# Four-layer graph neural network on 2048 nodes with a dense adjacency

A Trainium2 kernel in raw Bass, and a series of changes to it. Each change is traced through the code, then its result is given.

The kernel holds 2048 nodes as 16 tiles of 128 rows and runs four layers: masked attention, edge attention joined with a gated neighbour sum, a graph convolution, and a final convolution stack with two hidden projections. Each engine has its own program, and the programs are joined only by counting semaphores. Most operands are split into a `HI` and a `LO` part, so that three tensor-engine products, or two against the adjacency, stand for one precise product; mostly the scalar engine or the Pool makes the high parts and the vector engine the low ones. The eight banks of `ps` and the slots of `em`, `fill`, `es`, `agg` and `xb` are reused, and counts such as `e_read`, `p_lo`, `s_kept`, `z_ready` and `agg_lo` say when each may be written again.

## The inputs

The reference program's inputs, by name, type and shape:

~~~text
x: float32 [2048, 256]
adj: float32 [2048, 2048]
L0_gnn_weight: float32 [256, 256]
L0_gnn_bias: float32 [256]
L0_gnn_node_w: float32 [256, 1]
L0_gnn_edge_w: float32 [256, 256]
L1_gnn_W_sa: float32 [256, 256]
L1_gnn_a_sa: float32 [1, 512]
L1_gnn_W_gcnb: float32 [256, 256]
L1_gnn_b_gcnb: float32 [256]
L1_gnn_Wa: float32 [1, 512]
L1_gnn_ba: float32 [1]
L1_gnn_Wb: float32 [1, 512]
L1_gnn_bb: float32 [1]
L2_gnn_weight: float32 [256, 256]
L3_gnn_W1: float32 [256, 512]
L3_gnn_b1: float32 [512]
L3_gnn_W2: float32 [512, 512]
L3_gnn_b2: float32 [512]
L3_gnn_W3: float32 [512, 256]
L3_gnn_b3: float32 [256]
~~~

## The kernel

This version passes the check below. Parts that the changes do not touch are left out, as marked.

~~~python
from contextlib import ExitStack
import numpy as np
import concourse.bass as bass
from concourse import mybir
F32 = mybir.dt.float32
F32R = mybir.dt.float32r
BF16 = mybir.dt.bfloat16
F16 = mybir.dt.float16
ALU = mybir.AluOpType
ACT = mybir.ActivationFunctionType
AX_X = mybir.AxisListType.X
RMAX = bass.bass_isa.ReduceOp.max
RADD = bass.bass_isa.ReduceOp.add
HI, LO = 0, 1
class Chain:
    def __init__(self, eng, sem):
        self.eng, self.sem, self.base, self.n = eng, sem, 0, 0
    def link(self, ins):
        ins.then_inc(self.sem, 1)
        self.n += 1
        self.eng.wait_ge(self.sem, self.base + self.n)
    def enter(self, i, per_round):
# ... lines 23 to 30 left out
def pause(eng, turns):
    eng.sem_inc(turns, 1)
def tile(tensor, t):
    return tensor[:, bass.ds(t, 1), :].rearrange("p a d -> p (a d)")
def build(nc, x_in, adj_in, w0_in, b0_in, node_in, edge_in, wsa_in, asa_in, wg_in, bg_in,
          wa_in, ba_in, wb_in, bb_in, wl2_in, W1_in, b1_in, W2_in, b2_in, W3_in, b3_in, out):
    N, D = x_in.shape
    HID = W1_in.shape[1]
    P = 128
    T = N // P
    KD = D // P
    KH = HID // P
    CB = 512
    B = N // CB
    TB = CB // P
    HALF = N // 2
    BIG = 2.0 ** 53
    FAR = 1.0e38
    EPS = 1e-5
    SLOPE = 0.01
    XS = 2048.0
    TOP = 16384.0
    RE = 6
    DEEP = RE // 2
    AB = 4
    ROOMED = (4, 5)
    PRODUCTS, BOUND, SPLIT = 6, 8, 9
    PAIRS = T // 2
    G_BANK = (6, 7, 4, 5)
    AGG_TILES = (4, 3, 3, 2, 2, 2)
    AHEAD = 3
    STORED = T - TB
    ORDER = [t for k in range(TB) for t in (STORED + k, 3 * k, 3 * k + 1, 3 * k + 2)]
    ROW_BANK = (2, 3, 0, 1)
    P0 = [(what, b, f) for what, b in (("turn", 0), ("turn", 1), ("h", 0), ("turn", 2), ("h", 1), ("turn", 3), ("h", 2),
                                       ("h", 3)) for f in range(KD)]
    P0_SUP = len(P0)
    P0_GROUPS = P0_SUP + T
    TURNS, GROUP, KEPT = T // 2, 4 * KD * P, 3
    LATER_LOADED = {10: 4}
    PLACES = 75
    SUMMED = {t: t - 2 if t < TB - 1 else t - 3 for t in range(2, T) if t != TB - 1}
    HIGH_ROUND = {T - 4: range(0, 2), T - 3: range(2, 6), T - 2: range(6, 10)}
    TURN_BANK = (4, 5, 6, 6, 6, 7, 6, 6)
    AGG_EARLY = 8
    AGG_FIRST = (2, 2, 1, 1, 1, 1)
    assert HID == CB and N == 2 * 8 * P
    def kept_banks(t):
        return range(max(TB, t + 1) // TB, B) if t < T - 1 else ()
    def banks_kept(t, last):
        return sum(len(kept_banks(r)) for r in range(t)) + sum(c <= last for c in kept_banks(t))
    def kept_places():
# ... lines 83 to 91 left out
    KEPT_FIRST = kept_places()
    assert [KEPT_FIRST[0, c] for c in range(1, B)] == [TB * c - TB for c in range(1, B)]
    def kept_at(t, c):
        return KEPT_FIRST[t, c // TB] + c - max(c // TB * TB, t + 1)
    def adj_slot(t):
        return t if t < AB else AB + ROOMED.index(t) if t in ROOMED else (t - 2) % AB
    def adj_signals(t):
        return 16 * sum(adj_slot(r) == adj_slot(t) for r in range(t + 1))
    def w_tiles(w):
        return w.rearrange("(k p) n -> p k n", p=P)
    def vec_row(v):
        return v.rearrange("(a n) -> a n", a=1).to_broadcast([P, v.shape[0]])
    ctx = ExitStack()
    with ctx:
        def sb(stack, name, shape, dt=F32):
            return stack.enter_context(nc.sbuf_tensor(name, shape, dt))
        def pair(stack, name, shape, dt=F32R):
            return [sb(stack, name + n, shape, dt) for n in ("_hi", "_lo")]
        def sem(name):
            return ctx.enter_context(nc.semaphore(name))
# ... lines 112 to 148 left out
        ROOM_B = KD * (2 * D + 6)
# ... lines 150 to 160 left out
        ROW_AT = {t: t % 2 if t >= 2 * TB else 0 for t in range(TB, T)}
# ... lines 162 to 183 left out
        Z = sb(lay0, "Z", [P, T])
# ... lines 185 to 202 left out
        H = pair(lay1, "H", [P, T, D + 2])
# ... lines 204 to 228 left out
        F = sb(w3, "F", [P, T, D])
# ... lines 230 to 234 left out
        G = sb(lay23, "G", [P, T + AHEAD, HID])
        lay23.close()
        lay123.close()
        ps = ctx.enter_context(nc.psum_tensor("ps", [P, 8, CB], F32))
        def bank(n, cols=CB):
            return ps[:, n, 0:cols]
        def agg_bank(layer, b, f):
            return 4 + f + (2 * (b % 2) if layer else 0)
        def bank16(n):
            return ps[:, n, :].bitcast(F16)
# ... lines 245 to 249 left out
        def adj(b, jt):
            return adjT[:, bass.ds(b, 1), jt, :].rearrange("p a c -> p (a c)")
        def g16(t, part, c0=0, cols=HID):
            slot = t if t < STORED else t + AHEAD
            return G[:, slot, :].bitcast(F16)[:, part * HID + c0:part * HID + c0 + cols]
# ... lines 255 to 274 left out
        PT_landed = [sem(f"PT_landed{part}") for part in (HI, LO)]
        pv_mm, pv_read, xb_ready = sem("pv_mm"), sem("pv_read"), sem("xb_ready")
        y_normed = sem("y_normed")
        var_ready, rstd_ready = sem("var_ready"), sem("rstd_ready")
        turns = sem("turns")
        act_own, dve_own, pool_own = sem("act_own"), sem("dve_own"), sem("pool_own")
        l1_done, l2_done = sem("l1_done"), sem("l2_done")
        h1_done, h2_done = sem("h1_done"), sem("h2_done")
        conv_hi, conv_lo = sem("conv_hi"), sem("conv_lo")
        agg_mm, agg_hi, agg_lo = sem("agg_mm"), sem("agg_hi"), sem("agg_lo")
        wsmax_ready, wsmax_all, w16_ready = sem("wsmax_ready"), sem("wsmax_all"), sem("w16_ready")
        t16_mm, t16_read, sl_mm, sl_read = sem("t16_mm"), sem("t16_read"), sem("sl_mm"), sem("sl_read")
        ex_made = sem("ex_made")
        p1_mm, p1_hi, p1_lo, ex_ready = sem("p1_mm"), sem("p1_hi"), sem("p1_lo"), sem("ex_ready")
        w_exp, H_ready = sem("w_exp"), sem("H_ready")
        tm_ready, ef_ready, es_lo, e_used = sem("tm_ready"), sem("ef_ready"), sem("es_lo"), sem("e_used")
        g_mm, g_ev, gate_tanh, gate_ready = sem("g_mm"), sem("g_ev"), sem("gate_tanh"), sem("gate_ready")
        gated_ready, z_ready, sig_ready = sem("gated_ready"), sem("z_ready"), sem("sig_ready")
        dinv_ready, dsc_ready = sem("dinv_ready"), sem("dsc_ready")
# ... lines 294 to 302 left out
        CREDITS = {"act": ((h_f, 2), (r_copied, 2), (relu_ready, TB)), "dve": ((h_lo, 2), (r_maxed, 2), (y2_ready, 2))}
# ... lines 304 to 364 left out
        def _(pool):
# ... lines 366 to 374 left out
            def norm_factor(m, u):
                pool.wait_ge(var_ready, m + 1)
                own.link(nc.gpsimd.tensor_tensor(rstd[:, u, 0:1], mv[:, u, 1:2], epsc[:, :], ALU.add))
                nc.gpsimd.tensor_tensor(rstd[:, u, 1:2], rstd[:, u, 0:1], mhalf[:, 0:1], ALU.pow) \
                    .then_inc(rstd_ready, 1)
            def bias_x(t, u, used):
                wait_from(pool, used, t - 1)
                nc.gpsimd.tensor_tensor(xb[:, u, :], tile(x, t), brow[:, :], ALU.add).then_inc(xb_ready, 1)
            def place_row0():
                pool.wait_ge(s_kept, banks_kept(1, -1))
                pool.wait_ge(p0_mm, P0_GROUPS)
                for c in range(1, B):
                    nc.gpsimd.tensor_copy(kept[:, TB * c - TB:TB * c, :].rearrange("p a b -> p (a b)"),
                                          em[:, 1, c * CB:c * CB + CB]).then_inc(row0_placed, 1)
            def load_adj(t):
                slot = adj_slot(t)
                if t > ROOMED[-1]:
                    if t < 2 * AB + 2:
                        pool.wait_ge(adjT_landed[slot], 16)
                        pool.wait_ge(fill_ready, t - AB - 1)
                    else:
                        pool.wait_ge(fill_ready, t - AB + 1)
                nc.gpsimd.dma_start(adj_row(t), adj_in[t * P:(t + 1) * P, :]).then_inc(adj_landed[slot], 16)
            def load_weights():
                pool.wait_ge(fill_ready, ROOMED[-1] + 1)
                nc.gpsimd.dma_start(wsx[:, :, 0:D], w_tiles(wsa_in)).then_inc(wt1_landed, 16)
                nc.gpsimd.dma_start(arow, asa_in.to_broadcast([P, 2 * D])).then_inc(wt1_landed, 16)
                nc.gpsimd.dma_start(wgx[:, :, 0:D], w_tiles(wg_in)).then_inc(wt1_landed, 16)
                for g, w in enumerate((wa_in, wb_in)):
                    cols = w.rearrange("a (s k p) -> p s k a", s=2, p=P)
                    nc.gpsimd.dma_start(wgx[:, :, D + g:D + g + 1], cols[:, 0, :, :]).then_inc(wt1_landed, 16)
                    nc.gpsimd.dma_start(wsx[:, :, D + 2 + g:D + 3 + g], cols[:, 1, :, :]).then_inc(wt1_landed, 16)
            pool.wait_ge(x_first, 16)
            for c in range(B):
# ... lines 409 to 417 left out
            def load_later(t):
                k = ROW_AT[t]
                if t == TB:
                    pool.wait_ge(w16_ready, 1)
                elif rows_at(k, t) == 1:
                    pool.wait_ge(p1_mm, TURNS)
                    pool.wait_ge(w_ready, 2)
                else:
                    pool.wait_ge(row_turned[k], 16 * (rows_at(k, t) - 1))
                nc.gpsimd.dma_start(rowb[k], adj_in[t * P:(t + 1) * P, :]).then_inc(row_landed[k], 16)
            def conv_high(t):
                pool.wait_ge(y_normed, t + 1)
                nc.gpsimd.tensor_scalar(x16[:, 1 - HI, t, :], x[:, t, :], XS, None, ALU.mult).then_inc(conv_hi, 1)
            for t in range(T):
                norm_factor(t, t % 2)
                if t + 2 < T:
                    bias_x(t + 2, t % 2, pv_read)
                if t == 1:
                    load_weights()
                if 2 <= t < T - 2 * AB:
                    load_adj(t + 2 * AB)
                if t in LATER_LOADED:
                    load_later(LATER_LOADED[t])
                if t >= T - 3:
                    conv_high(t)
                if t == T - 3:
                    load_later(TB + 1)
            def own_tile(b, k):
                return adjT[:, b, b * TB + k, k * P:(k + 1) * P]
            def add_diagonal(b):
                pool.wait_ge(tm_ready, 2 * PAIRS * (b + 1))
                pool.wait_ge(agg_mm, KD * (b + 1))
                for k in range(TB):
                    nc.gpsimd.tensor_tensor(own_tile(b, k), own_tile(b, k), identb[:, :], ALU.add).then_inc(diag_added, 1)
            def take_diagonal(b):
                pool.wait_ge(agg_mm, KD * (B + b + 1))
                for k in range(TB):
                    nc.gpsimd.tensor_tensor(own_tile(b, k), own_tile(b, k), identb[:, :], ALU.subtract) \
# ... lines 456 to 500 left out
        def _(pe):
            mm = nc.tensor.matmul
            def project(to, s, cols, w, width, tiles=None):
                tiles = tiles or range(KD)
                for k in tiles:
                    for a, b in ((HI, HI), (HI, LO), (LO, HI)):
                        ins = mm(to, s[a][:, k, cols], w[b][:, k, 0:width],
                                 start=(k == 0 and (a, b) == (HI, HI)),
                                 stop=(k == tiles[-1] and a == LO))
                return ins
            pe.wait_ge(const_ready, 3)
            def group0(n):
                if n >= 4:
                    pe.wait_ge(p0_lo, n - 3)
                to = 4 + n % 4
                if n < P0_SUP:
                    what, b, f = P0[n]
                    if what == "turn":
                        for k in range(TB):
                            if k % 2 == 0:
                                pe.wait_ge(x_landed[b] if b or k else x_first, 16)
                            ins = nc.tensor.transpose(ps[:, to, k * P:(k + 1) * P],
                                                      x[:, b * TB + k, f * P:(f + 1) * P], ident[:, :])
                    else:
                        pe.wait_ge(we_ready, 1)
                        pe.wait_ge(p0_lo, P0.index(("turn", b, KD - 1)) + 1)
                        for k in range(KD):
                            for p, q in ((HI, HI), (HI, LO), (LO, HI)):
                                ins = mm(bank(to), wes[p][:, k, f * P:(f + 1) * P], xT0[q][:, k, b * CB:(b + 1) * CB],
                                         start=(k == 0 and (p, q) == (HI, HI)), stop=(k == KD - 1 and p == LO))
                else:
                    t = n - P0_SUP
                    pe.wait_ge(w_ready, 1)
                    ins = project(bank(to, D + 2), xT0, slice(t * P, (t + 1) * P), w0s, D + 2)
                ins.then_inc(p0_mm, 1)
# ... lines 536 to 610 left out
            def project16(g):
                if g == 0:
                    pe.wait_ge(w16_ready, 1)
                    pe.wait_ge(e_read, 2 * T)
                if g >= 2:
                    pe.wait_ge(p1_hi, 2 * g - 2)
                    pe.wait_ge(p1_lo, 2 * g - 2)
                    pe.wait_ge(ex_made, g - 1)
                pe.wait_ge(t16_read, g + 1)
                for t in (2 * g, 2 * g + 1):
                    for k in range(KD):
                        for p, q in ((HI, HI), (HI, LO), (LO, HI)):
                            ins = mm(bank(t % 4, D + 4), turned16(t, p, k), w16[:, q, k, :],
                                     start=(k == 0 and (p, q) == (HI, HI)), stop=(k == KD - 1 and p == LO))
                ins.then_inc(p1_mm, 1)
            def left_row(b):
                pe.wait_ge(ex_made, 2 * b + 2)
                if b == 0:
                    pe.wait_ge(t16_read, 6)
                if b == 2:
                    pe.wait_ge(t16_read, TURNS)
                if b % 2:
                    pe.wait_ge(sl_read, (b + 1) // 2)
                for k in range(TB):
                    ins = nc.tensor.transpose(ps[:, 6 if b == 2 else 7, k * P:(k + 1) * P],
                                              ex[:, b * TB + k, 1:2].to_broadcast([P, P]), ident[:, :])
                ins.then_inc(sl_mm, 1)
            def aggregate_tiles(layer, b, f, jts):
                for jt in jts:
                    if jt == 0:
                        n = layer * B + b
                        if n == B + 1:
                            pe.wait_ge(g_ev, B * TB)
                        else:
                            wait_from(pe, agg_lo, (n - 1 if n <= B else n - 2) * KD + f + 1)
                    if f == 0 and isinstance(b, int) and b == 0:
                        pe.wait_ge(conv_lo, layer * T + jt + 1)
                    for part in (HI, LO):
                        ins = mm(bank(agg_bank(layer, b, f)), x16[:, 1 - part, jt, f * P:(f + 1) * P],
                                 adj(b, jt), start=(jt == 0 and part == HI),
                                 stop=(jt == T - 1 and part == LO))
                    if jt == T - 1:
                        ins.then_inc(agg_mm, 1)
            def aggregate(layer, b, f):
                aggregate_tiles(layer, b, f, range(T))
            def agg_early(*jts):
                for jt in jts:
                    if jt == 0:
                        pe.wait_ge(t16_read, 2)
                        for k in range(AB):
                            pe.wait_ge(adjT_landed[k], 16)
                    for f in range(KD):
                        aggregate_tiles(0, 0, f, (jt,))
# ... lines 664 to 671 left out
                turn16(g + 1)
                if g > 1:
                    project16(g)
                agg_early(g - 1)
                if g == 4:
                    left_row(0)
            project16(TURNS - 1)
            agg_early(TURNS - 2, TURNS - 1)
            left_row(1)
            def attend(b, pair):
                pe.wait_ge(es_lo, b * PAIRS + pair + 1)
                for jt in (2 * pair, 2 * pair + 1):
                    for k in range(TB):
                        if jt == 0 and b:
                            pe.wait_ge(z_ready, (b - 1) * TB + k + 1)
                        for p, q in ((HI, HI), (HI, LO), (LO, HI)):
                            ins = mm(bank(k, D + 2), es[p][:, (b * T + jt) % RE, k * P:(k + 1) * P], H[q][:, jt, :],
                                     start=(jt == 0 and (p, q) == (HI, HI)), stop=(jt == T - 1 and p == LO))
                ins.then_inc(e_used, 1)
            def neighbours(b):
                pe.wait_ge(agg_lo, (b + 1) * KD)
                for k in range(TB):
                    project(bank(G_BANK[k], D + 2), agg, slice(k * P, (k + 1) * P), wgs, D + 2).then_inc(g_mm, 1)
            def block1(b):
                first, tiles = (0, AGG_TILES) if b else (AGG_EARLY, AGG_FIRST)
                wait_from(pe, g_ev, b * TB)
                if b:
                    for k in range(2):
                        pe.wait_ge(row_turned[k], 16 * rows_at(k, b * TB + TB - 1))
                for pair in range(PAIRS):
                    if pair < len(tiles):
                        for jt in range(first, first + tiles[pair]):
                            for f in range(KD):
                                aggregate_tiles(0, b, f, (jt,))
                        first += tiles[pair]
                    if b == 0 and pair == 0:
                        left_row(2)
                        left_row(3)
                        pe.wait_ge(H_ready, 2)
                        pe.wait_ge(p1_lo, T)
                    attend(b, pair)
                    if pair == len(tiles) - 1:
                        if b == 0:
                            pe.wait_ge(sl_read, B)
                        neighbours(b)
            for b in range(B):
                block1(b)
            pe.drain().then_inc(l1_done, 1)
            def out2(b):
                pe.wait_ge(w_ready, 3)
                for k in range(TB):
                    if k == 0:
                        pe.wait_ge(agg_lo, (B + b + 1) * KD)
                    pe.wait_ge(relu_ready, TB + (b - 1) * TB + k + 1)
                    project(bank(k, D), agg, slice(k * P, (k + 1) * P), wls, D).then_inc(o2_mm, 1)
            pe.wait_ge(diag_added, TB)
            for jt in range(T):
                for f in range(KD):
                    aggregate_tiles(1, 0, f, (jt,))
            for b in range(1, B):
                pe.wait_ge(diag_added, TB * (b + 1))
                aggregate(1, b, 0)
                out2(b - 1)
                aggregate(1, b, 1)
            out2(B - 1)
            pe.drain().then_inc(l2_done, 1)
            def hidden1(b):
                pe.wait_ge(agg_lo, (2 * B + b + 1) * KD)
                for o in range(KH):
                    pe.wait_ge(h_f, 2 + b * KH + o - 1)
                    for k in range(KD):
                        for p, q in ((HI, HI), (HI, LO), (LO, HI)):
                            ins = mm(bank(o % 2), W1s[p][:, k, o * P:(o + 1) * P], agg[q][:, k, :],
                                     start=(k == 0 and (p, q) == (HI, HI)), stop=(k == KD - 1 and p == LO))
                    ins.then_inc(h_mm, 1)
            def rows(b, ws, width, last=False, uncounted=0, tiles=range(TB)):
                for k in tiles:
                    n = b * TB + k
                    if last and k >= 2:
                        pe.wait_ge(h_f, 2 + (b + 1) * KH)
                    else:
                        pe.wait_ge(r_copied, 2 + n - 1 - uncounted)
                    to = ROW_BANK[k] if last else 2 + k % 2
                    for o in range(KH):
                        if k == 0:
                            pe.wait_ge(h_lo, 2 + b * KH + o + 1)
                        for p, q in ((HI, HI), (HI, LO), (LO, HI)):
                            ins = mm(bank(to, width), hh[p][:, o, k * P:(k + 1) * P], ws[q][:, o, :],
                                     start=(o == 0 and (p, q) == (HI, HI)), stop=(o == KH - 1 and p == LO))
                    ins.then_inc(r_mm, 1)
            pe.wait_ge(diag_gone, TB)
            for jt in range(T):
# ... lines 764 to 776 left out
            def hidden2(b, o):
                pe.wait_ge(h_f, 2 + (B + b - 1) * KH + o + 1)
                for jt in range(T):
                    for part in (HI, LO):
                        ins = mm(bank(4 + o), g16(jt, part, o * P, P), adj(b, jt),
                                 start=(jt == 0 and part == HI), stop=(jt == T - 1 and part == LO))
                ins.then_inc(h_mm, 1)
# ... lines 784 to 788 left out
                                 start=(i == 0 and part == HI), stop=(i == T - 1 and part == LO))
                    if i == T - 1:
                        ins.then_inc(h_mm, 1)
            pe.wait_ge(wp_ready, 3)
            with pe.Fori(1, B) as b:
                hidden2(b, 0)
                rows(B + b - 1, W3s, D, uncounted=TB)
                for o in range(1, KH):
                    hidden2(b, o)
            for o in range(KH):
                pe.wait_ge(h_lo, 2 + (2 * B - 1) * KH + o + 1)
                for k in range(TB):
                    if o == 0 and k < 2:
                        pe.wait_ge(r_copied, 2 + (2 * B - 1) * TB + k - 1 - TB)
                    for p, q in ((HI, HI), (HI, LO), (LO, HI)):
                        ins = mm(bank(ROW_BANK[k], D), hh[p][:, o, k * P:(k + 1) * P], W3s[q][:, o, :],
                                 start=(o == 0 and (p, q) == (HI, HI)), stop=(o == KH - 1 and p == LO))
                    if o == KH - 1:
                        ins.then_inc(r_mm, 1)
            pe.drain().then_inc(h2_done, 1)
            for i, jt in enumerate(ORDER):
                pe.wait_ge(c3_lo, T + i + 1)
                for k in range(TB):
                    for part in (HI, LO):
                        ins = mm(bank(4 + k, D), adjT[:, 0, jt, k * P:(k + 1) * P], f16[:, jt, part * D:part * D + D],
                                 start=(i == 0 and part == HI), stop=(i == T - 1 and part == LO))
                    if i == T - 1:
                        ins.then_inc(o3_mm, 1)
# ... lines 817 to 831 left out
        def _(act):
# ... lines 833 to 836 left out
            def group0(n):
                act.wait_ge(p0_mm, n + 1)
                if n < P0_SUP:
                    what, b, f = P0[n]
                    to = (xT0 if what == "turn" else hT)[HI][:, f, b * CB:(b + 1) * CB]
                    run(to, bank(4 + n % 4), ACT.Copy).then_inc(p0_hi, 1)
                else:
                    run(supf[:, n - P0_SUP, :], bank(4 + n % 4, D), ACT.Copy).then_inc(p0_hi, 1)
            def make_fill(t):
                act.wait_ge(adj_landed[adj_slot(t)], adj_signals(t))
                if t >= 2:
                    act.wait_ge(e_read, 2 * (t - 1))
                run(fill[:, t % 2, :], adj_row(t), ACT.Copy, scale=BIG, bias=-BIG,
                    accum_out=deg[:, t:t + 1]).then_inc(fill_ready, 1)
            def keep_row(t, banks=range(B)):
                for c in (c for c in kept_banks(t) if c in banks):
                    first = max(TB * c, t + 1)
                    act.wait_ge(e_mm, B * t + c + 1)
                    at = kept_at(t, first)
                    to = kept[:, at:at + TB * c + TB - first, :].rearrange("p a b -> p (a b)")
                    run(to if t else em[:, 1, c * CB:c * CB + CB], ps[:, c, (first - TB * c) * P:CB], ACT.Copy) \
                        .then_inc(s_kept, 1)
            def exp_row(t):
                act.wait_ge(e_maxed, t + 1)
                run(em[:, t % 2, :], em[:, t % 2, :], ACT.Exp, bias=negm[:, t:t + 1], accum_out=Z[:, t:t + 1]) \
                    .then_inc(exp_done, 1)
            def p_high(t):
                wait_from(act, PT_landed[HI], 16 * t)
                act.wait_ge(exp_done, t + 1)
                for h in range(2):
                    cols = slice(h * HALF, (h + 1) * HALF)
                    if t:
                        act.wait_ge(p_lo, 2 * t - 1 + h)
                    run(ph[:, cols], em[:, t % 2, cols], ACT.Copy, scale=TOP).then_inc(p_hi, 1)
            for n in range(P0_SUP):
                group0(n)
            make_fill(0)
            keep_row(0)
            for n in range(P0_SUP, P0_SUP + 2):
                group0(n)
            exp_row(0)
            for n in range(P0_SUP + 2, P0_SUP + 7):
                group0(n)
            p_high(0)
            for n in range(P0_SUP + 7, P0_GROUPS):
                group0(n)
            def support_high(c):
                part0 = slice(c * T // TB, (c + 1) * T // TB)
                run(sup[:, part0, 0:D], supf[:, part0, :], ACT.Copy, scale=g1[:, 2:3]).then_inc(sup_hi, 1)
            make_fill(1)
            keep_row(1, (1, 2))
            act.wait_ge(scale_ready, 1)
            support_high(0)
            keep_row(1, (3,))
            act.wait_ge(node_neg, 1)
            run(nl[:, :], nl[:, :], ACT.Exp, bias=nst[:, 2:3], accum_out=nst[:, 3:4]).then_inc(node_exp, 1)
            for c in range(1, TB):
                support_high(c)
            def conv_high(tiles):
                for t in tiles:
                    if t == 0:
                        act.wait_ge(fill_ready, T - 2)
                    act.wait_ge(y_normed, t + 1)
                    run(x16[:, 1 - HI, t, :], x[:, t, :], ACT.Copy, scale=XS).then_inc(conv_hi, 1)
            make_fill(2)
            keep_row(2)
            exp_row(1)
            p_high(1)
            for t in range(2, T):
                if t > TB - 1:
                    keep_row(t)
                if t + 1 < T:
                    make_fill(t + 1)
                if t + 1 == TB - 1:
                    keep_row(t + 1)
                exp_row(t)
                p_high(t)
                conv_high(HIGH_ROUND.get(t, ()))
            conv_high(range(10, 12))
            def turned_read(g):
                act.wait_ge(t16_mm, g + 1)
                act.wait_ge(e_read, 2 * T)
                if g >= KEPT:
                    act.wait_ge(p1_mm, g - KEPT + 1)
                run(xT16[:, g % KEPT, :], bank16(TURN_BANK[g]), ACT.Copy).then_inc(t16_read, 1)
            def projected(g):
                act.wait_ge(p1_mm, g + 1)
                two, at = slice(2 * g, 2 * g + 2), 2 * (g % 2)
                own.link(run(vj[:, two, :], ps[:, at:at + 2, D:D + 1], ACT.Exp, scale=gw[:, 4:5]))
                for i in range(2):
                    t = 2 * g + i
                    run(H[HI][:, t, 0:D], bank(at + i, D), ACT.Copy, scale=vj[:, t, :]).then_inc(p1_hi, 1)
            def column(first, last):
                run(H[HI][:, first:last, D:D + 1], vj[:, first:last, :], ACT.Copy).then_inc(H_ready, 1)
            def left_row(b):
                act.wait_ge(sl_mm, b + 1)
                run(slrow[:, b * CB:(b + 1) * CB], bank(6 if b == 2 else 7), ACT.Copy).then_inc(sl_read, 1)
            def agg_high(layer, b, f):
                act.wait_ge(agg_mm, (layer * B + b) * KD + f + 1)
                run(agg[HI][:, f, :], bank(agg_bank(layer, b, f)), ACT.Copy, scale=1.0 / XS).then_inc(agg_hi, 1)
            def edge_exp(b, pair):
                n, s = b * PAIRS + pair, slice(2 * (b * PAIRS + pair) % RE, 2 * (b * PAIRS + pair) % RE + 2)
                act.wait_ge(tm_ready, 2 * (n + 1))
                wait_from(act, e_used, n + 1 - DEEP)
                own.link(run(es[HI][:, s, :], tm[:, s, :], ACT.Exp, scale=SLOPE - 1.0))
                run(tm[:, s, :], tm[:, s, :], ACT.Exp, scale=SLOPE - 1.0).then_inc(ef_ready, 1)
            def gates(b):
                act.wait_ge(g_ev, (b + 1) * TB)
                run(gate[:, :, :], gate[:, :, :], ACT.Tanh, scale=0.5).then_inc(gate_tanh, 1)
            def gated(b):
                act.wait_ge(gate_ready, b + 1)
                for k in range(TB):
                    run(g4[:, k, :], g4[:, k, :], ACT.Copy, scale=gate[:, k, 1:2]).then_inc(gated_ready, 1)
            def sigmoid(b, k):
                m = b * TB + k
                act.wait_ge(z_ready, m + 1)
                own.link(run(z[:, k, :], z[:, k, :], ACT.Tanh, scale=0.5))
                act.wait_ge(y_normed, T + m - 1)
                run(y[:, k % 2, :], z[:, k, :], ACT.Copy, scale=0.5, bias=0.5).then_inc(sig_ready, 1)
            def conv_high(layer, t, scale):
                act.wait_ge(y_normed, layer * T + t + 1)
                run(x16[:, 1 - HI, t, :], x[:, t, :], ACT.Copy, scale=scale).then_inc(conv_hi, 1)
            def block1(b):
                for pair in range(DEEP, PAIRS):
                    if b and pair - DEEP < TB:
                        sigmoid(b - 1, pair - DEEP)
                    edge_exp(b, pair)
                    if pair == 6:
                        for f in range(KD):
                            agg_high(0, b, f)
                        if b == B - 1:
                            act.wait_ge(dsc_ready, 1)
                            for t in range(2 * TB):
                                conv_high(1, t, dsc[:, t:t + 1])
                gates(b)
                if b < B - 1:
                    edge_exp(b + 1, 0)
                gated(b)
                if b < B - 1:
                    edge_exp(b + 1, 1)
                    edge_exp(b + 1, 2)
            turned_read(0)
            turned_read(1)
            act.wait_ge(y_normed, T - 3)
            run(x16[:, 1 - HI, T - 4, :], x[:, T - 4, :], ACT.Copy, scale=XS).then_inc(conv_hi, 1)
            projected(0)
            projected(1)
# ... lines 984 to 996 left out
            act.wait_ge(ex_ready, 1)
            run(wi[:, :], ex[:, :, 1], ACT.Exp, scale=SLOPE).then_inc(w_exp, 1)
            edge_exp(0, 2)
            for b in range(B):
# ... lines 1001 to 1011 left out
            def relu2(b, tiles=range(TB)):
                for k in tiles:
                    n = b * TB + k
                    act.wait_ge(o2_mm, n + 1)
                    act.wait_ge(y2_ready, 2 + n - 1)
                    run(xb[:, k % 2, :], bank(k, D), ACT.Relu, scale=dinv[:, bass.ds(n, 1)]).then_inc(relu_ready, 1)
            agg_high(1, 0, 0)
            for b in range(1, B):
                agg_high(1, b - 1, 1)
                relu2(b - 1)
                agg_high(1, b, 0)
            agg_high(1, B - 1, 1)
            act.wait_ge(agg_mm, 2 * B * KD)
            for k in range(TB):
                relu2(B - 1, (k,))
                for t in range(3 * k, 3 * k + 3):
                    conv_high(2, t, XS)
            for t in range(T - TB, T):
                conv_high(2, t, XS)
            act.wait_ge(wh_landed, 80)
            for f, s in ((W1f[:, :, :], W1s), (W2f, W2s)):
                run(s[HI][:, :, :], f, ACT.Copy).then_inc(wp_hi, 1)
            act.drain().then_inc(l2_done, 1)
            act.wait_ge(l2_done, 4)
            act.wait_ge(wh_landed, 80)
            def hidden(b, o, frm, bias, scale):
                n = b * KH + o
                act.wait_ge(h_mm, n + 1)
                run(hh[HI][:, o, :], bank(frm), ACT.Relu, bias=bias[:, o:o + 1], scale=scale)
                act.wait_ge(r_maxed, 2 + n - 1)
                run(hf[:, o % 2, :], bank(frm), ACT.Relu, bias=bias[:, o:o + 1], scale=scale).then_inc(h_f, 1)
            def rows(b, to, first, width, tiles=range(TB)):
                for k in tiles:
                    act.wait_ge(r_mm, b * TB + k + 1)
                    run(tile(to, b * TB + k + first), bank(2 + k % 2, width), ACT.Copy).then_inc(r_copied, 1)
            def mid(b):
                for o in range(KH):
# ... lines 1049 to 1087 left out
        def _(dve):
# ... lines 1089 to 1102 left out
            def moments(u):
                own.link(nc.vector.bn_stats(stats[:, u, :], y[:, u, :]))
                pause(dve, turns)
                nc.vector.bn_aggr(mv[:, u, :], stats[:, u, :]).then_inc(var_ready, 1)
# ... lines 1107 to 1118 left out
            def support_scale():
                dve.wait_ge(gmax_ready, 1)
                own.link(nc.vector.reduce_max(g1[:, 1:2], bank(5, P), AX_X))
                own.link(ts(g1[:, 3:4], g1[:, 1:2], 1e-30, 1.0 / TOP, ALU.max, ALU.mult))
                nc.vector.reciprocal(g1[:, 2:3], g1[:, 3:4]).then_inc(scale_ready, 1)
            def masked_max(t, u, h):
                dve.wait_ge(e_mm, B * t + 2 * h + 2)
                wait_from(dve, s_kept, banks_kept(t, 2 * h + 1))
                pause(dve, turns)
                banks = ps[:, 2 * h:2 * h + 2, :].rearrange("p a b -> p (a b)")
                cols = slice(h * HALF, (h + 1) * HALF)
                nc.vector.tensor_tensor_reduce(out=em[:, u, cols], in0=banks, in1=fill[:, t % 2, cols], scale=1.0,
                                               scalar=-3.0e38, op0=ALU.add, op1=ALU.max,
                                               accum_out=mx[:, u, h:h + 1]).then_inc(e_read, 1)
            def p_low(t, u):
                wait_from(dve, PT_landed[LO], 16 * t)
                for h in range(2):
                    dve.wait_ge(p_hi, 2 * t + h + 1)
                    cols = slice(h * HALF, (h + 1) * HALF)
                    stt(pl[:, cols], em[:, u, cols], TOP, ph[:, cols], ALU.mult, ALU.subtract).then_inc(p_lo, 1)
            def final0(t, u):
                dve.wait_ge(exp_done, t + 1)
                own.link(ts(rowf[:, u, 0:1], negm[:, t:t + 1], BIG / 2, nl[:, t:t + 1], ALU.is_lt, ALU.mult))
                own.link(nc.vector.reciprocal(rowf[:, u, 1:2], Z[:, t:t + 1]))
                own.link(tt(rowf[:, u, 2:3], rowf[:, u, 0:1], rowf[:, u, 1:2], ALU.mult))
                dve.wait_ge(pv_mm, t + 1)
                dve.wait_ge(xb_ready, t + 1)
                stt(y[:, u, :], bank(6 + u, D), rowf[:, u, 2:3], xb[:, u, :], ALU.mult, ALU.add).then_inc(pv_read, 1)
                dve.wait_ge(pv_read, t + 1)
                moments(u)
            def maxima(t, u):
                dve.wait_ge(fill_ready, t + 1)
                for h in range(2):
                    if t == 1:
                        dve.wait_ge(row0_placed, 2 * h + 1)
                    masked_max(t, u, h)
                dve.wait_ge(e_read, 2 * t + 2)
                ts(negm[:, t:t + 1], mx[:, u, 0:1], mx[:, u, 1:2], -1.0, ALU.max, ALU.mult).then_inc(e_maxed, 1)
            def weight_products():
                dve.wait_ge(wt1_landed, 7 * 16)
                for k in range(KD):
                    for g, c in ((0, D), (1, 0)):
# ... lines 1161 to 1163 left out
                nc.vector.tensor_reduce(gw[:, 0:1], wsx.rearrange("p a b -> p (a b)"), AX_X, ALU.max,
                                        apply_absolute_value=True).then_inc(wsmax_ready, 1)
            def weight_parts():
                dve.wait_ge(wsmax_all, 1)
# ... lines 1168 to 1175 left out
            def conv_first(tiles):
                for t in tiles:
                    if t == 0:
                        dve.wait_ge(fill_ready, T)
                    dve.wait_ge(conv_hi, t + 1)
                    stt(x16[:, 1 - LO, t, :], x[:, t, :], XS, x16[:, 1 - HI, t, :], ALU.mult, ALU.subtract) \
                        .then_inc(conv_lo, 1)
            def projected(g):
                two, at = slice(2 * g, 2 * g + 2), 2 * (g % 2)
# ... lines 1185 to 1275 left out
            def agg_low(layer, b, f):
                dve.wait_ge(agg_hi, (layer * B + b) * KD + f + 1)
                stt(agg[LO][:, f, :], bank(agg_bank(layer, b, f)), 1.0 / XS, agg[HI][:, f, :].bitcast(F32),
                    ALU.mult, ALU.subtract).then_inc(agg_lo, 1)
# ... lines 1280 to 1352 left out
            def conv_low(layer, t, scale):
                dve.wait_ge(conv_hi, layer * T + t + 1)
                stt(x16[:, 1 - LO, t, :], x[:, t, :], scale, x16[:, 1 - HI, t, :], ALU.mult, ALU.subtract) \
                    .then_inc(conv_lo, 1)
# ... lines 1357 to 1385 left out
            own.link(nc.vector.tensor_copy(wls[HI][:, :, :], wlf[:, :, :]))
            low(wls[LO][:, :, :], wlf[:, :, :], wls[HI][:, :, :]).then_inc(w_ready, 1)
            def block2(b, between=lambda k: None):
                for k in range(TB):
                    n = b * TB + k
                    dve.wait_ge(relu_ready, TB + n + 1)
                    if k >= 2:
                        normed(2 * T + n - 2, k % 2, tile(x, n - 2))
                    y_free(2 * T + n)
                    tt(y[:, k % 2, :], xb[:, k % 2, :], tile(x, n), ALU.add).then_inc(y2_ready, 1)
                    dve.wait_ge(y2_ready, 2 + n + 1)
                    moments(k % 2)
                    between(k)
                for k in (TB - 2, TB - 1):
                    normed(2 * T + b * TB + k, k % 2, tile(x, b * TB + k))
            agg_low(1, 0, 0)
            for b in range(1, B):
                agg_low(1, b - 1, 1)
                block2(b - 1)
                agg_low(1, b, 0)
            agg_low(1, B - 1, 1)
            block2(B - 1, lambda k: [conv_low(2, t, XS) for t in range(3 * k, 3 * k + 3)])
            for t in range(T - TB, T):
                conv_low(2, t, XS)
            for n, (f, s) in enumerate(((W1f[:, :, :], W1s), (W2f, W2s))):
                dve.wait_ge(wp_hi, n + 1)
                low(s[LO][:, :, :], f, s[HI][:, :, :]).then_inc(wp_ready, 1)
            dve.drain().then_inc(l2_done, 1)
            dve.wait_ge(l2_done, 4)
            def weight_bound(i, w):
                nc.vector.tensor_reduce(wm[:, i, 0:1], w.rearrange("p a b -> p (a b)"), AX_X, ALU.max,
                                        apply_absolute_value=True).then_inc(wmax_ready, 1)
            def hidden_low(b, first=0):
                for o in range(KH):
                    n = b * KH + o
                    dve.wait_ge(h_f, 2 + n + 1)
                    low(hh[LO][:, o, :], hf[:, o % 2, :], hh[HI][:, o, :]).then_inc(h_lo, 1)
                    nc.vector.reduce_max(gm[:, bass.ds(n - first, 1)], hf[:, o % 2, :], AX_X).then_inc(r_maxed, 1)
            def bound_scale(n):
# ... lines 1425 to 1429 left out
                own.link(ts(g1[:, 3:4], g1[:, 1:2], wm[:, n - 2, 1:2], 1e-30, ALU.mult, ALU.max))
                nc.vector.reciprocal(g1[:, 2:3], g1[:, 3:4]).then_inc(scale_ready, 1)
            agg_low(2, 0, 0)
            weight_bound(0, W2f)
# ... lines 1434 to 1479 left out
_INS = ['x', 'adj', 'L0_gnn_weight', 'L0_gnn_bias', 'L0_gnn_node_w', 'L0_gnn_edge_w', 'L1_gnn_W_sa', 'L1_gnn_a_sa',
        'L1_gnn_W_gcnb', 'L1_gnn_b_gcnb', 'L1_gnn_Wa', 'L1_gnn_ba', 'L1_gnn_Wb', 'L1_gnn_bb', 'L2_gnn_weight',
        'L3_gnn_W1', 'L3_gnn_b1', 'L3_gnn_W2', 'L3_gnn_b2', 'L3_gnn_W3', 'L3_gnn_b3']
def kernel(**inputs):
# ... lines 1484 to 1487 left out
    for name in _INS:
        a = np.ascontiguousarray(inputs[name])
        arrays[f"in_{name}"] = a
        args.append(nc.dram_tensor(f"in_{name}", a.shape, mybir.dt.from_np(a.dtype), kind="ExternalInput").ap())
    out = nc.dram_tensor("out", inputs["x"].shape, F32, kind="ExternalOutput").ap()
# ... lines 1493 to 1495 left out
~~~

## The check

Each version is built for the chip and then run in the instruction-level simulator with its race detector on. The run must end, and the outputs must be finite and agree with the reference within bounds. A version can fail by a data race (a PSUM bank conflict among them), a semaphore race, a deadlock, NaN or inf, wrong values, a read of memory that it has not written, or a refusal by the build. The simulator fills memory that was never written with NaN and refuses most reads of bytes that still belong to an earlier tile.

## Change 1, to the kernel above

~~~diff
--- before.py
+++ after.py
@@ -67,7 +67,7 @@
     P0_SUP = len(P0)
     P0_GROUPS = P0_SUP + T
     TURNS, GROUP, KEPT = T // 2, 4 * KD * P, 3
-    LATER_LOADED = {10: 4}
+    LATER_LOADED = {8: 4}
     PLACES = 75
     SUMMED = {t: t - 2 if t < TB - 1 else t - 3 for t in range(2, T) if t != TB - 1}
     HIGH_ROUND = {T - 4: range(0, 2), T - 3: range(2, 6), T - 2: range(6, 10)}
@@ -281,6 +281,7 @@
         l1_done, l2_done = sem("l1_done"), sem("l2_done")
         h1_done, h2_done = sem("h1_done"), sem("h2_done")
         conv_hi, conv_lo = sem("conv_hi"), sem("conv_lo")
+        half_hi, half_lo = sem("half_hi"), sem("half_lo")
         agg_mm, agg_hi, agg_lo = sem("agg_mm"), sem("agg_hi"), sem("agg_lo")
         wsmax_ready, wsmax_all, w16_ready = sem("wsmax_ready"), sem("wsmax_all"), sem("w16_ready")
         t16_mm, t16_read, sl_mm, sl_read = sem("t16_mm"), sem("t16_read"), sem("sl_mm"), sem("sl_read")
@@ -429,13 +430,13 @@
                 pool.wait_ge(y_normed, t + 1)
                 nc.gpsimd.tensor_scalar(x16[:, 1 - HI, t, :], x[:, t, :], XS, None, ALU.mult).then_inc(conv_hi, 1)
             for t in range(T):
+                if 2 <= t < T - 2 * AB:
+                    load_adj(t + 2 * AB)
                 norm_factor(t, t % 2)
                 if t + 2 < T:
                     bias_x(t + 2, t % 2, pv_read)
                 if t == 1:
                     load_weights()
-                if 2 <= t < T - 2 * AB:
-                    load_adj(t + 2 * AB)
                 if t in LATER_LOADED:
                     load_later(LATER_LOADED[t])
                 if t >= T - 3:
@@ -720,7 +721,10 @@
             def out2(b):
                 pe.wait_ge(w_ready, 3)
                 for k in range(TB):
-                    if k == 0:
+                    if k == 0 and b == B - 1:
+                        pe.wait_ge(agg_lo, (B + b + 1) * KD - 1)
+                        pe.wait_ge(half_lo, 1)
+                    elif k in (0, 2):
                         pe.wait_ge(agg_lo, (B + b + 1) * KD)
                     pe.wait_ge(relu_ready, TB + (b - 1) * TB + k + 1)
                     project(bank(k, D), agg, slice(k * P, (k + 1) * P), wls, D).then_inc(o2_mm, 1)
@@ -903,13 +907,15 @@
             exp_row(1)
             p_high(1)
             for t in range(2, T):
-                if t > TB - 1:
+                if t > TB:
                     keep_row(t)
                 if t + 1 < T:
                     make_fill(t + 1)
                 if t + 1 == TB - 1:
                     keep_row(t + 1)
                 exp_row(t)
+                if t + 1 == TB:
+                    keep_row(t + 1)
                 p_high(t)
                 conv_high(HIGH_ROUND.get(t, ()))
             conv_high(range(10, 12))
@@ -1020,8 +1026,11 @@
                 agg_high(1, b - 1, 1)
                 relu2(b - 1)
                 agg_high(1, b, 0)
-            agg_high(1, B - 1, 1)
             act.wait_ge(agg_mm, 2 * B * KD)
+            for h in range(2):
+                cols = slice(h * CB // 2, (h + 1) * CB // 2)
+                run(agg[HI][:, 1, cols], ps[:, agg_bank(1, B - 1, 1), cols], ACT.Copy, scale=1.0 / XS) \
+                    .then_inc((half_hi, agg_hi)[h], 1)
             for k in range(TB):
                 relu2(B - 1, (k,))
                 for t in range(3 * k, 3 * k + 3):
@@ -1148,6 +1157,8 @@
                 moments(u)
             def maxima(t, u):
                 dve.wait_ge(fill_ready, t + 1)
+                if t == TB:
+                    dve.wait_ge(p_lo, 2 * t - 2)
                 for h in range(2):
                     if t == 1:
                         dve.wait_ge(row0_placed, 2 * h + 1)
@@ -1403,7 +1414,11 @@
                 agg_low(1, b - 1, 1)
                 block2(b - 1)
                 agg_low(1, b, 0)
-            agg_low(1, B - 1, 1)
+            for h in range(2):
+                cols = slice(h * CB // 2, (h + 1) * CB // 2)
+                dve.wait_ge((half_hi, agg_hi)[h], (1, 2 * B * KD)[h])
+                stt(agg[LO][:, 1, cols], ps[:, agg_bank(1, B - 1, 1), cols], 1.0 / XS, agg[HI][:, 1, cols].bitcast(F32),
+                    ALU.mult, ALU.subtract).then_inc((half_lo, agg_lo)[h], 1)
             block2(B - 1, lambda k: [conv_low(2, t, XS) for t in range(3 * k, 3 * k + 3)])
             for t in range(T - TB, T):
                 conv_low(2, t, XS)
~~~

The change issues `load_adj` and row 4's `load_later` earlier, moves `keep_row(TB)` ahead of `p_high(3)` with a new `p_lo` wait in `maxima`, and splits the last `agg` conversion into halves. Two things are to be checked: whether `masked_max` of row 4 overwrites its `em` slot only after row 2's readers finish, and whether `out2` reads only `agg` columns that `half_lo` and `agg_lo` cover.

Rows 2 and 4 share `em` slot 0. At `t == TB` the new `dve.wait_ge(p_lo, 2 * t - 2)` asks for 6, and `p_low` adds two counts a row, so rows 0 to 2 are through. `p_low` itself waits on `p_hi`, so `p_high(2)` has read as well. That place is ordered.

In `out2(3)`, k = 0 and 1 read columns 0 to 255 after `agg_lo` 15 (f = 0) and `half_lo` 1 (f = 1, first half); k = 2 waits for `agg_lo` 16. Those columns are covered.

Both halves come from one bank: `agg_bank(1, B - 1, 1)` is 4 + 1 + 2 = 7. The scalar engine signals `half_hi` after columns 0 to 255 and goes on to read columns 256 to 511. The vector engine's first `stt` waits for `half_hi` 1 and reads bank 7 too, with no wait on that second copy. The Trainium skill's PSUM page counts two engines reading one bank and quadrant as a collision even at disjoint columns.

Verdict: it fails with a data race.

Result: the version failed with a data race.

~~~text
PsumBankConflict: PSUM bank conflict (core 0): DVE READ(ps) and the earlier Activation READ(ps) both use PSUM bank 7, partitions 0-31, and nothing orders them: the earlier instruction is Activation instruction #346 and engine DVE is only synchronized with Activation instructions through #345. Two engines may not access one 2048-byte PSUM bank within the same 32-partition quadrant at the same time, reads included and whether or not their bytes overlap (here partitions 0-127 on Activation and 0-127 on DVE): the bank is one single-ported RAM per partition and the hardware does not arbitrate. On trn2 the NEFF runs to completion and NRT reports TRAINIUM_NC_ERROR_TYPE_PSUM_COLLISION (NRT_EXEC_COMPLETED_WITH_ERR, code 1004), a colliding read can return corrupted data and a colliding Activation or DVE write is mostly dropped; measured for every pairing of a PE write, an Activation read or write and a DVE read or write in one block, clean across quadrants and across banks. Order the two with a semaphore wait, or put them on different banks. (neuron-cc's scheduler fences such pairs, in a pass concourse does not run; Tile serializes the accesses to each PSUM bank.)
[cut]
~~~

## Change 2, to the kernel above

~~~diff
--- before.py
+++ after.py
@@ -429,13 +429,13 @@
                 pool.wait_ge(y_normed, t + 1)
                 nc.gpsimd.tensor_scalar(x16[:, 1 - HI, t, :], x[:, t, :], XS, None, ALU.mult).then_inc(conv_hi, 1)
             for t in range(T):
+                if 2 <= t < T - 2 * AB:
+                    load_adj(t + 2 * AB)
                 norm_factor(t, t % 2)
                 if t + 2 < T:
                     bias_x(t + 2, t % 2, pv_read)
                 if t == 1:
                     load_weights()
-                if 2 <= t < T - 2 * AB:
-                    load_adj(t + 2 * AB)
                 if t in LATER_LOADED:
                     load_later(LATER_LOADED[t])
                 if t >= T - 3:
@@ -795,16 +795,7 @@
                 rows(B + b - 1, W3s, D, uncounted=TB)
                 for o in range(1, KH):
                     hidden2(b, o)
-            for o in range(KH):
-                pe.wait_ge(h_lo, 2 + (2 * B - 1) * KH + o + 1)
-                for k in range(TB):
-                    if o == 0 and k < 2:
-                        pe.wait_ge(r_copied, 2 + (2 * B - 1) * TB + k - 1 - TB)
-                    for p, q in ((HI, HI), (HI, LO), (LO, HI)):
-                        ins = mm(bank(ROW_BANK[k], D), hh[p][:, o, k * P:(k + 1) * P], W3s[q][:, o, :],
-                                 start=(o == 0 and (p, q) == (HI, HI)), stop=(o == KH - 1 and p == LO))
-                    if o == KH - 1:
-                        ins.then_inc(r_mm, 1)
+            rows(2 * B - 1, W3s, D, last=True, uncounted=TB)
             pe.drain().then_inc(h2_done, 1)
             for i, jt in enumerate(ORDER):
                 pe.wait_ge(c3_lo, T + i + 1)
~~~

The change moves `load_adj` to the head of the Pool's loop body and replaces the written-out last row products with `rows(2 * B - 1, W3s, D, last=True, uncounted=TB)`. Two things are to be checked: whether the `h_f`, `h_lo` and `r_copied` waits in `rows` are all reached and free each `ROW_BANK` bank, and whether `load_adj`'s `fill_ready` count arrives without the `norm_factor` and `bias_x` now behind it.

`rows(7, ...)` has n = 28 + k. For k = 0 and 1, in banks 2 and 3, it waits on `r_copied` 25 and 26, the values of the deleted `2 + (2 * B - 1) * TB + k - 1 - TB`. At k = 0 it waits on `h_lo` 31 to 34, again the deleted counts. For k = 2 and 3, in banks 0 and 1, `h_f` must reach 34: two credits plus 32 calls of `hidden`. The last call needs `h_mm` 32, which `hidden2(3, 3)` issued earlier, and `r_maxed` 32, which rests on calls up to 29. All counts arrive, no bank is entered on fewer waits, and `r_mm` still rises four times in order of k.

At turn 2 `load_adj(10)` asks for `fill_ready` 7, given by `make_fill(6)`, whose `e_read` 10 covers rows 0 to 4. `norm_factor(2)` waits for `final0(2)`, which `SUMMED` puts in round 5, and serves row 2 after that. `bias_x(4)` serves `final0(4)`, round 7. At every turn the distances are the same, so the count arrives first.

Verdict: it passes the check.

Result: the version passed the check.

## Change 3, to the kernel above

~~~diff
--- before.py
+++ after.py
@@ -429,13 +429,13 @@
                 pool.wait_ge(y_normed, t + 1)
                 nc.gpsimd.tensor_scalar(x16[:, 1 - HI, t, :], x[:, t, :], XS, None, ALU.mult).then_inc(conv_hi, 1)
             for t in range(T):
+                if 2 <= t < T - 2 * AB:
+                    load_adj(t + 2 * AB)
                 norm_factor(t, t % 2)
                 if t + 2 < T:
                     bias_x(t + 2, t % 2, pv_read)
                 if t == 1:
                     load_weights()
-                if 2 <= t < T - 2 * AB:
-                    load_adj(t + 2 * AB)
                 if t in LATER_LOADED:
                     load_later(LATER_LOADED[t])
                 if t >= T - 3:
@@ -678,6 +678,17 @@
             project16(TURNS - 1)
             agg_early(TURNS - 2, TURNS - 1)
             left_row(1)
+            def attend_first(b):
+                for low in (False, True):
+                    pe.wait_ge(es_lo if low else ef_ready, b * PAIRS + 1)
+                    for jt in (0, 1):
+                        for k in range(TB):
+                            if jt == 0 and not low:
+                                pe.wait_ge(z_ready, (b - 1) * TB + k + 1)
+                            for p, q in ((LO, HI),) if low else ((HI, HI), (HI, LO)):
+                                ins = mm(bank(k, D + 2), es[p][:, (b * T + jt) % RE, k * P:(k + 1) * P], H[q][:, jt, :],
+                                         start=(jt == 0 and (p, q) == (HI, HI)), stop=False)
+                ins.then_inc(e_used, 1)
             def attend(b, pair):
                 pe.wait_ge(es_lo, b * PAIRS + pair + 1)
                 for jt in (2 * pair, 2 * pair + 1):
@@ -709,7 +720,10 @@
                         left_row(3)
                         pe.wait_ge(H_ready, 2)
                         pe.wait_ge(p1_lo, T)
-                    attend(b, pair)
+                    if b and pair == 0:
+                        attend_first(b)
+                    else:
+                        attend(b, pair)
                     if pair == len(tiles) - 1:
                         if b == 0:
                             pe.wait_ge(sl_read, B)
~~~

The change moves `load_adj` to the head of the Pool's loop body and, for later blocks, runs the first pair through `attend_first`, which starts the high products on `ef_ready` and the low ones on `es_lo`. Two things are to be checked: whether `ef_ready` guarantees the final contents of `es[HI]` for that pair, and whether `load_adj`'s `fill_ready` count arrives without the `norm_factor` and `bias_x` behind it.

`edge_exp` writes `es[HI]` through `own.link`, which counts that write's completion and waits for it. Only then does the second `run` write `tm` and signal `ef_ready`. Pair 0 of block b is n = 8b, so `ef_ready` 8b + 1 stands behind its finished `es[HI]` slots, and the low pass waits for `es_lo` 8b + 1. In banks 0 to 3 `start` falls only on the (HI, HI) product of jt = 0, after `z_ready` (b - 1) * 4 + k + 1; the low pass adds to the same groups. `e_used` rises once, after the last low product, as in `attend`. No other printed line writes `es[HI]`, and a slot is written again only after `e_used`, so the high contents are final when read.

At turn 7 `load_adj(15)` asks for `fill_ready` 12. `make_fill(11)` gives it after `e_read` 20, which is rows 0 to 9. `norm_factor(7)` waits for the moments of `final0(7)`, and `SUMMED` places row 7 in round 10. `bias_x(9)` supplies `xb_ready` for `final0(9)`, round 12. Turns 2 to 6 keep the same distances, so the count does not need either call.

Verdict: it passes the check.

Result: the version passed the check.

## Change 4, on top of change 3

This one passes the check and is taken as given; some later changes start from it.

~~~diff
--- before.py
+++ after.py
@@ -738,16 +738,42 @@
                         pe.wait_ge(agg_lo, (B + b + 1) * KD)
                     pe.wait_ge(relu_ready, TB + (b - 1) * TB + k + 1)
                     project(bank(k, D), agg, slice(k * P, (k + 1) * P), wls, D).then_inc(o2_mm, 1)
+            def out2_last():
+                for f in range(KD):
+                    pe.wait_ge(agg_lo, (2 * B - 1) * KD + f + 1)
+                    for k in range(TB):
+                        if f == 0:
+                            pe.wait_ge(relu_ready, TB + (B - 2) * TB + k + 1)
+                        for p, q in ((HI, HI), (HI, LO), (LO, HI)):
+                            ins = mm(bank(k, D), agg[p][:, f, k * P:(k + 1) * P], wls[q][:, f, 0:D],
+                                     start=(f == 0 and (p, q) == (HI, HI)), stop=(f == KD - 1 and p == LO))
+                        if f == KD - 1:
+                            ins.then_inc(o2_mm, 1)
+            def last_tiles():
+                for jt in range(T - TB, T + 1):
+                    if jt < T:
+                        pe.wait_ge(conv_hi, T + jt + 1)
+                        for f in range(KD):
+                            mm(bank(agg_bank(1, 0, f)), x16[:, 1 - HI, jt, f * P:(f + 1) * P], adj(0, jt),
+                               start=False, stop=False)
+                    if jt > T - TB:
+                        pe.wait_ge(conv_lo, T + jt)
+                        for f in range(KD):
+                            ins = mm(bank(agg_bank(1, 0, f)), x16[:, 1 - LO, jt - 1, f * P:(f + 1) * P], adj(0, jt - 1),
+                                     start=False, stop=(jt == T))
+                            if jt == T:
+                                ins.then_inc(agg_mm, 1)
             pe.wait_ge(diag_added, TB)
-            for jt in range(T):
+            for jt in range(T - TB):
                 for f in range(KD):
                     aggregate_tiles(1, 0, f, (jt,))
+            last_tiles()
             for b in range(1, B):
                 pe.wait_ge(diag_added, TB * (b + 1))
                 aggregate(1, b, 0)
                 out2(b - 1)
                 aggregate(1, b, 1)
-            out2(B - 1)
+            out2_last()
             pe.drain().then_inc(l2_done, 1)
             def hidden1(b):
                 pe.wait_ge(agg_lo, (2 * B + b + 1) * KD)
~~~

## Change 5, to the kernel above

~~~diff
--- before.py
+++ after.py
@@ -67,7 +67,7 @@
     P0_SUP = len(P0)
     P0_GROUPS = P0_SUP + T
     TURNS, GROUP, KEPT = T // 2, 4 * KD * P, 3
-    LATER_LOADED = {10: 4}
+    LATER_LOADED = {8: 4}
     PLACES = 75
     SUMMED = {t: t - 2 if t < TB - 1 else t - 3 for t in range(2, T) if t != TB - 1}
     HIGH_ROUND = {T - 4: range(0, 2), T - 3: range(2, 6), T - 2: range(6, 10)}
@@ -281,6 +281,7 @@
         l1_done, l2_done = sem("l1_done"), sem("l2_done")
         h1_done, h2_done = sem("h1_done"), sem("h2_done")
         conv_hi, conv_lo = sem("conv_hi"), sem("conv_lo")
+        half_hi, half_lo = sem("half_hi"), sem("half_lo")
         agg_mm, agg_hi, agg_lo = sem("agg_mm"), sem("agg_hi"), sem("agg_lo")
         wsmax_ready, wsmax_all, w16_ready = sem("wsmax_ready"), sem("wsmax_all"), sem("w16_ready")
         t16_mm, t16_read, sl_mm, sl_read = sem("t16_mm"), sem("t16_read"), sem("sl_mm"), sem("sl_read")
@@ -429,13 +430,13 @@
                 pool.wait_ge(y_normed, t + 1)
                 nc.gpsimd.tensor_scalar(x16[:, 1 - HI, t, :], x[:, t, :], XS, None, ALU.mult).then_inc(conv_hi, 1)
             for t in range(T):
+                if 2 <= t < T - 2 * AB:
+                    load_adj(t + 2 * AB)
                 norm_factor(t, t % 2)
                 if t + 2 < T:
                     bias_x(t + 2, t % 2, pv_read)
                 if t == 1:
                     load_weights()
-                if 2 <= t < T - 2 * AB:
-                    load_adj(t + 2 * AB)
                 if t in LATER_LOADED:
                     load_later(LATER_LOADED[t])
                 if t >= T - 3:
@@ -720,7 +721,10 @@
             def out2(b):
                 pe.wait_ge(w_ready, 3)
                 for k in range(TB):
-                    if k == 0:
+                    if k == 0 and b == B - 1:
+                        pe.wait_ge(agg_lo, (B + b + 1) * KD - 1)
+                        pe.wait_ge(half_lo, 1)
+                    elif k in (0, 2):
                         pe.wait_ge(agg_lo, (B + b + 1) * KD)
                     pe.wait_ge(relu_ready, TB + (b - 1) * TB + k + 1)
                     project(bank(k, D), agg, slice(k * P, (k + 1) * P), wls, D).then_inc(o2_mm, 1)
@@ -903,13 +907,15 @@
             exp_row(1)
             p_high(1)
             for t in range(2, T):
-                if t > TB - 1:
+                if t > TB:
                     keep_row(t)
                 if t + 1 < T:
                     make_fill(t + 1)
                 if t + 1 == TB - 1:
                     keep_row(t + 1)
                 exp_row(t)
+                if t + 1 == TB:
+                    keep_row(t + 1)
                 p_high(t)
                 conv_high(HIGH_ROUND.get(t, ()))
             conv_high(range(10, 12))
@@ -1020,8 +1026,11 @@
                 agg_high(1, b - 1, 1)
                 relu2(b - 1)
                 agg_high(1, b, 0)
-            agg_high(1, B - 1, 1)
             act.wait_ge(agg_mm, 2 * B * KD)
+            for h in range(2):
+                cols = slice(h * CB // 2, (h + 1) * CB // 2)
+                run(agg[HI][:, 1, cols], ps[:, agg_bank(1, B - 1, 1), cols], ACT.Copy, scale=1.0 / XS) \
+                    .then_inc((half_hi, agg_hi)[h], 1)
             for k in range(TB):
                 relu2(B - 1, (k,))
                 for t in range(3 * k, 3 * k + 3):
@@ -1403,7 +1412,11 @@
                 agg_low(1, b - 1, 1)
                 block2(b - 1)
                 agg_low(1, b, 0)
-            agg_low(1, B - 1, 1)
+            for h in range(2):
+                cols = slice(h * CB // 2, (h + 1) * CB // 2)
+                dve.wait_ge((half_hi, agg_hi)[h], (1, 2 * B * KD)[h])
+                stt(agg[LO][:, 1, cols], ps[:, agg_bank(1, B - 1, 1), cols], 1.0 / XS, agg[HI][:, 1, cols].bitcast(F32),
+                    ALU.mult, ALU.subtract).then_inc((half_lo, agg_lo)[h], 1)
             block2(B - 1, lambda k: [conv_low(2, t, XS) for t in range(3 * k, 3 * k + 3)])
             for t in range(T - TB, T):
                 conv_low(2, t, XS)
~~~

The change issues `load_adj` and row 4's `load_later` earlier, moves `keep_row(TB)` ahead of `p_high(3)`, and splits the last `agg` conversion into halves, the first signalled by `half_hi` and `half_lo`. Two things are to be checked: whether `out2` reads only `agg` columns that `half_lo` and `agg_lo` cover, and whether `masked_max` of row 4 is ordered after row 2's reads of the same `em` slot.

In `out2(3)`, k = 0 and 1 wait for `agg_lo` 15 and `half_lo` 1, which cover columns 0 to 255, and k = 2 waits for `agg_lo` 16. The columns are covered. A second fault lies in their making: after `half_hi` the scalar engine reads the second half of bank 7 while the vector engine reads the first, unordered. That is in the graph convolution, so the masked attention is met before it.

Rows 2 and 4 share `em` slot 0. `p_low(2)` reads it and brings `p_lo` to 5 and 6. `masked_max` of row 4 writes it after `fill_ready` 5, `e_mm` 18 and `s_kept` 13, the first bank of `keep_row(4)`. That call and `make_fill(4)` now both stand ahead of `p_high(3)`, the call that waits for `p_lo` 5 and 6; the latest one behind them is `p_high(2)`, with 3 and 4. No printed wait reaches `p_low(2)`. The Trainium skill's PSUM page calls the vector queue strict FIFO, yet the detector does not take queue order for a wait, so the write to `em` races with the read.

Verdict: it fails with a data race.

Result: the version failed with a data race.

~~~text
RaceCondition: Single-core race (core 0)
WRITE(em) without proper synchronization with prior op READ(em) which is DVE instruction #87, but this WRITE is only synchronized with DVE instructions through #85.
Prior Instruction I-7231 : DVE TensorScalarPtr wait:S[p_hi]>=5 out=[dt.float16@pl_set:[[2048, 128], [1, 1024]]] in=[dt.float32@em_set:[[4096, 128], [1, 1024]], 16384, dt.float16@ph_set:[[2048, 128], [1, 1024]]] op0=AluOpType.mult reverse0=False op1=AluOpType.subtract reverse1=False apply_transpose=False is_tensor_scalar_addr=False is_scalar_tensor_tensor=True is_tensor_tensor_scan=False negate_second_output=False  update:S[p_lo]++1
[cut]
~~~

## Change 6, on top of change 4

~~~diff
--- before.py
+++ after.py
@@ -678,17 +678,6 @@
             project16(TURNS - 1)
             agg_early(TURNS - 2, TURNS - 1)
             left_row(1)
-            def attend_first(b):
-                for low in (False, True):
-                    pe.wait_ge(es_lo if low else ef_ready, b * PAIRS + 1)
-                    for jt in (0, 1):
-                        for k in range(TB):
-                            if jt == 0 and not low:
-                                pe.wait_ge(z_ready, (b - 1) * TB + k + 1)
-                            for p, q in ((LO, HI),) if low else ((HI, HI), (HI, LO)):
-                                ins = mm(bank(k, D + 2), es[p][:, (b * T + jt) % RE, k * P:(k + 1) * P], H[q][:, jt, :],
-                                         start=(jt == 0 and (p, q) == (HI, HI)), stop=False)
-                ins.then_inc(e_used, 1)
             def attend(b, pair):
                 pe.wait_ge(es_lo, b * PAIRS + pair + 1)
                 for jt in (2 * pair, 2 * pair + 1):
@@ -720,10 +709,7 @@
                         left_row(3)
                         pe.wait_ge(H_ready, 2)
                         pe.wait_ge(p1_lo, T)
-                    if b and pair == 0:
-                        attend_first(b)
-                    else:
-                        attend(b, pair)
+                    attend(b, pair)
                     if pair == len(tiles) - 1:
                         if b == 0:
                             pe.wait_ge(sl_read, B)
~~~

The change removes `attend_first`, so the first pair of every block goes through `attend` and waits on `es_lo` before any of its products. Two things are to be checked: whether `es_lo` for a later block's first pair can be signalled without work that waits on that pair's `e_used`, and whether `attend` overwrites banks 0 to 3 only after `z_ready` shows that the previous block's results were read.

In the version it starts from, `attend_first` signals only once: `ins.then_inc(e_used, 1)` after its low pass, and that pass has already waited for `es_lo` 8b + 1. Its high products raised no semaphore, so no engine could have moved on because of them, and holding them until `es_lo` takes nothing from its producers. On the scalar side `edge_exp(b, 0)` has n = 8b and asks for `e_used` n + 1 - DEEP = 8b - 2, which the pairs of block b - 1 up to its pair 5 supply; this pair's own count is 8b + 1. The `es_lo` signal needs no product of the pair that waits for it.

For b > 0, `attend(b, 0)` at jt = 0 waits for `z_ready` (b - 1) * TB + k + 1 before the first product into bank k, for k = 0 to 3. That is the count `sigmoid(b - 1, k)` takes as z being made. Only then comes `start`, on (HI, HI), and jt = 1 adds to the same four banks. `e_used` rises once for the pair. The previous block's results are out before each bank is restarted.

Verdict: it passes the check.

Result: the version passed the check.

## Change 7, on top of change 4

~~~diff
--- before.py
+++ after.py
@@ -943,13 +943,15 @@
             exp_row(1)
             p_high(1)
             for t in range(2, T):
-                if t > TB - 1:
+                if t > TB:
                     keep_row(t)
                 if t + 1 < T:
                     make_fill(t + 1)
                 if t + 1 == TB - 1:
                     keep_row(t + 1)
                 exp_row(t)
+                if t + 1 == TB:
+                    keep_row(t + 1)
                 p_high(t)
                 conv_high(HIGH_ROUND.get(t, ()))
             conv_high(range(10, 12))
~~~

The change moves the scalar engine's `keep_row(TB)` from the start of its round to the place between `exp_row(3)` and `p_high(3)`. Two things are to be checked: whether row 4's `e_mm` signals can arrive before `p_high(3)` has run, and whether `masked_max` of row 4 is still ordered after `p_low(2)` has read the same `em` slot.

`keep_row(4)` waits for `e_mm` 18, 19 and 20, one for each kept bank. It now stands after `exp_row(3)`, which has waited for `e_maxed` 4. `maxima` of row 3 gives that count only after `e_read` 8, and its `masked_max` calls waited for `s_kept` up to 12. Row 3's readers have therefore left banks 0 to 3 before `p_high(3)`, which reads `em` and writes `ph`, not a bank. The banks behind row 4's `e_mm` do not depend on `p_high(3)`.

Rows 2 and 4 use `em` slot 0. `p_low(2)` reads it in two halves and raises `p_lo` to 5 and 6. `p_high(3)` waits for exactly those counts, and in the version it starts from `keep_row(4)` followed that call, so `s_kept` 13 carried the order to `masked_max` of row 4. Now `s_kept` 13 is raised with `p_high(2)` the latest behind it, whose waits are `p_lo` 3 and 4. `fill_ready` 5 comes from `make_fill(4)`, earlier still. One vector queue holds both instructions, but the detector does not take queue order for a wait, so the write to `em` is unordered with that read.

Verdict: it fails with a data race.

Result: the version failed with a data race.

~~~text
RaceCondition: Single-core race (core 0)
WRITE(em) without proper synchronization with prior op READ(em) which is DVE instruction #87, but this WRITE is only synchronized with DVE instructions through #85.
Prior Instruction I-7233 : DVE TensorScalarPtr wait:S[p_hi]>=5 out=[dt.float16@pl_set:[[2048, 128], [1, 1024]]] in=[dt.float32@em_set:[[4096, 128], [1, 1024]], 16384, dt.float16@ph_set:[[2048, 128], [1, 1024]]] op0=AluOpType.mult reverse0=False op1=AluOpType.subtract reverse1=False apply_transpose=False is_tensor_scalar_addr=False is_scalar_tensor_tensor=True is_tensor_tensor_scan=False negate_second_output=False  update:S[p_lo]++1
[cut]
~~~
